# A change to a kernel

A Trainium2 kernel in raw Bass. Each change is traced through the code before it is run; then its result is given, and at the end why.

## The inputs

From the reference program:

~~~python
kernel_name = 'mk_gnn_resnorm_d2_gnn_r8_0d7f06'
~~~

The reference program's inputs, by name, type and shape:

~~~text
x: float32 [12500, 128]
src: int32 [212500]
dst: int32 [212500]
edge_attr_128: float32 [212500, 128]
L0_gnn_WQ: float32 [128, 128]
L0_gnn_WK: float32 [128, 128]
L0_gnn_WV: float32 [128, 128]
L0_gnn_WE: float32 [128, 128]
L0_gnn_bn_gamma: float32 [128]
L0_gnn_bn_beta: float32 [128]
L1_gnn_W: float32 [128, 128]
L1_gnn_att_src: float32 [128]
L1_gnn_att_dst: float32 [128]
L1_gnn_bias_gat: float32 [128]
L1_gnn_W1: float32 [128, 128]
L1_gnn_b1: float32 [128]
L1_gnn_g1: float32 [128]
L1_gnn_be1: float32 [128]
L1_gnn_W2: float32 [128, 128]
L1_gnn_b2: float32 [128]
L1_gnn_g2: float32 [128]
L1_gnn_be2: float32 [128]
~~~

## The kernel

This version passes the check below. Parts that the changes do not touch are left out, as marked.

~~~python
from contextlib import ExitStack
import concourse.bass as bass
from concourse import mybir
F32 = mybir.dt.float32
I32 = mybir.dt.int32
ALU = mybir.AluOpType
ACT = mybir.ActivationFunctionType
AX = mybir.AxisListType.X
P = 128
D = 128
H = 8
DH = D // H
N = 12500
E = 212500
G = 512
NG = -(-N // G)
NP = NG * G
T = G // P
CE = 512
K = CE // P
U, V = 8, 16
B = 8
STAGES = 3
NC = -(-(-(-E // CE)) // V) * V
CR = 104
CJ = NC // CR
W = 64
SG = N // NG
# ... lines 29 to 31 left out
SHIFTS = N // W + 1
# ... lines 33 to 43 left out
assert V % U == 0 and U == B and NG * SG == N and (NG - 5) % 4 == 0 and CR * CJ == NC and LAST <= P and NG % 2 == 1
WQ, WK, WV, WE, W1G, WM1, WM2 = range(7)
(GAMMA0, BETA0, ASRC, ADST, BGAT, B1, G1, BE1, B2, G2, BE2) = range(11)
class Steps:
    def __init__(self, eng, sem, start=0):
        self.eng, self.sem, self.start, self.n = eng, sem, start, 0
    def ordered(self, ins):
        self.n += 1
        ins.then_inc(self.sem, 1)
        self.eng.wait_ge(self.sem, self.start + self.n)
def alone(eng, passed):
    eng.sem_inc(passed, 1)
def lead(eng, sems, by):
    for sem in sems:
        eng.sem_inc(sem, by)
def counted(nc, ctx, m, name):
    m["used"].append(ctx.enter_context(nc.semaphore(name)))
    return m["used"][-1]
def over_groups(eng, body):
    with eng.Fori(0, NG // 2) as turn:
# ... lines 64 to 66 left out
def over_groups_ahead(eng, body, slots=2):
    with eng.Fori(0, (NG - 5) // slots) as turn:
# ... lines 69 to 71 left out
        body(g, g % slots)
def exists(g):
    return not isinstance(g, int) or g < NG
def over_chunks(eng, body, last, slots):
    turns = last // slots - 1
    with eng.Fori(0, turns) as turn:
        for u in range(slots):
            body(turn * slots + u, u, False)
    for c in range(turns * slots, last):
        body(c, c % slots, True)
def over_far_windows(eng, m, body):
    most = eng.value_load(m["base_row"][FAR_ROW:FAR_ROW + 1, NC:NC + 1], min_val=0, max_val=N - 1)
    with eng.If(most >= W):
        with eng.register() as visit:
            eng.reg_mov(visit, 0)
            def windows(c):
                reach = eng.value_load(m["base_row"][FAR_ROW:FAR_ROW + 1, bass.ds(c, 1)], min_val=0, max_val=N - 1)
                with eng.If(reach >= W):
                    with eng.Fori(1, reach // W + 1) as j:
                        eng.reg_add(visit, visit, 1)
                        body(c, j, eng.snap(visit, min_val=1, max_val=NC * SHIFTS))
            with eng.Fori(0, NC - 1) as c:
                windows(c)
            windows(NC - 1)
def window_base(nc, eng, m, c, j):
# ... lines 97 to 102 stand in the diff
    entry = ap[bass.ds(i, 1)]
    return entry.rearrange("a p k d -> p (a k) d") if len(ap.shape) == 4 else entry.rearrange("a p k -> p (a k)")
def before(i, slot, each, slots):
    return (i - slot) * (each // slots)
def landed(i, slot, each, slots):
    return before(i, slot, each, slots) + each
def build(nc, xt, xk, src_cols, dst_rows, dst_cols, edges, weights, vectors, out):
    with ExitStack() as ctx:
        def sb(name, shape, dt=F32):
            return ctx.enter_context(nc.sbuf_tensor(name, shape, dt))
        def dram(name, shape, dt=F32):
            return nc.dram_tensor(name, shape, dt, kind="Internal").ap()
        m = {}
        m["q_table"] = dram("q_table", [NP, D])
        m["kv_table"] = dram("kv_table", [NP, 2 * D])
        m["xl_table"] = dram("xl_table", [NP, ROW1])
        m["ad_row"] = dram("ad_row", [NP])
        m["x1t_table"] = dram("x1t_table", [P, NP])
        m["den_rows"] = dram("den_rows", [H, NP])
        m["inv_rows"] = dram("inv_rows", [H, NP])
        m["den_row1"] = dram("den_row1", [NP])
        m["inv_row1"] = dram("inv_row1", [NP])
        m["base_table"] = dram("base_table", [NC], I32)
        m["far_table"] = dram("far_table", [NC], I32)
        m["acc"] = sb("acc", [P, 2, NP])
        m["dst_local"] = sb("dst_local", [P, NC, K])
        m["base_row"] = sb("base_row", [P, NC + 1], I32)
# ... lines 130 to 135 left out
        m["passed"] = ctx.enter_context(nc.semaphore("passed"))
        m["rows_in"] = [ctx.enter_context(nc.semaphore(f"rows_in{i}")) for i in range(V)]
# ... lines 138 to 140 left out
        m["third"] = sb("third", [P, NP])
# ... lines 142 to 145 left out
def edges0(nc, m, xk, src_cols, dst_rows, dst_cols, edges, weights, vectors):
    with ExitStack() as ctx:
        sem = lambda name: counted(nc, ctx, m, name)
        sb = lambda name, shape, dt=F32: ctx.enter_context(nc.sbuf_tensor(name, shape, dt))
        ps = lambda name, shape: ctx.enter_context(nc.psum_tensor(name, shape, F32))
        acc = m["acc"]
# ... lines 152 to 158 left out
        rows = acc[0:CR, 0, 0:CJ * CE].rearrange("p (j e) -> p j e", e=CE)
        low = acc[0:CR, 0, CJ * CE:2 * CJ * CE].rearrange("p (j e) -> p j e", e=CE)
        rows_i = acc[0:CR, 0, 2 * CJ * CE:3 * CJ * CE].bitcast(I32).rearrange("p (j e) -> p j e", e=CE)
        cols_i = acc[:, 0, 3 * CJ * CE:3 * CJ * CE + NC * K].bitcast(I32).rearrange("p (c k) -> p c k", k=K)
        nodes_x = acc[:, 1, :].rearrange("p (g k q) -> p g k q", k=T, q=P)
# ... lines 164 to 177 left out
        kv_in = m["rows_in"][0:U]
# ... lines 179 to 181 left out
        mult, clear = sem("mult"), sem("cleared")
        idx = sb("idx", [P, 2, B * K], I32)
        eat = sb("eat", [P, 4, CE])
        qw = sb("qw", [W, 4, D])
        kv = sb("kv_g", [P, U, K, 2 * D])
# ... lines 187 to 197 left out
        block = ctx.enter_context(nc.Block())
        @block.sync
        def _(sp):
            sp.dma_start(rows_i, dst_rows.rearrange("(p j) e -> p j e", j=CJ)).then_inc(rows_in, 16)
            sp.dma_start(cols_i, dst_cols).then_inc(cols_in, 16)
            def load_src(first, i):
                sp.dma_start(idx[:, i], src_cols[:, bass.ds(first, B * K)]).then_inc(src_in[i], 16)
            def load_edges(c, u):
                sp.dma_start(eat[:, u % 4], edges[bass.ds(c, 1)].rearrange("a d e -> d (a e)")).then_inc(edge_in[u % 4], 16)
            def load_window(c, u):
                base = sp.value_load(m["base_row"][0:1, bass.ds(c, 1)], min_val=0, max_val=N - 1)
                sp.dma_start(qw[:, u % 4], m["q_table"][bass.ds(base, W), :]).then_inc(window_in[u % 4], 16)
            load_src(0, 0)
            load_src(B * K, 1)
# ... lines 212 to 220 left out
            sp.dma_start(m["base_row"][0:1, 0:NC], m["base_table"].unsqueeze(0)).then_inc(base_back, 16)
            sp.dma_start(m["base_row"][FAR_ROW:FAR_ROW + 1, 0:NC], m["far_table"].unsqueeze(0)).then_inc(base_back, 16)
            sp.dma_start(base_all_i[:], m["base_table"].partition_broadcast(P)).then_inc(base_back, 16)
# ... lines 224 to 233 left out
            for u in range(4):
                load_window(u, u)
            def body(c, v, peeled):
                sp.wait_ge(spread, c + 1 + LEAD)
                if not (peeled and c + 4 >= NC):
                    load_edges(c + 4, v)
                    load_window(c + 4, v)
                if v % B == 5 and not (peeled and c + 11 >= NC):
                    sp.wait_ge(kv_in[7], landed(c, v % U, 16 * K, U))
                    load_src((c - v) * K + (v // B + 2) * (B * K), v // B)
            over_chunks(sp, body, NC, V)
        @block.gpsimd
        def _(pool):
            nc.gpsimd.memset(m["ident"][:], 0.0).then_inc(ident_zero, 1)
            pool.wait_ge(ident_zero, 1)
            nc.gpsimd.affine_select(out=m["ident"][:], in_=m["ident"][:], compare_op=ALU.not_equal, fill=1.0,
                                    base=0, pattern=[[-1, P]], channel_multiplier=1).then_inc(made, 1)
            nc.gpsimd.iota(m["iota"][:], pattern=[[1, W]], base=0, channel_multiplier=0,
                           allow_small_or_imprecise_dtypes=True).then_inc(made, 1)
            nc.gpsimd.iota(m["shifts"][:], pattern=[[W, SHIFTS]], base=0, channel_multiplier=0,
# ... lines 254 to 256 left out
            nc.gpsimd.memset(acc[:, 0], 0.0).then_inc(clear, 1)
            def gather(c, v, last=False):
                u, i = v % U, v // B
                if u == 0:
                    pool.wait_ge(src_in[i], landed(c, v, 16, V))
                alone(pool, m["passed"])
                for k in range(-(-LAST // P) if last else K):
                    nc.gpsimd.indirect_dma_start(
                        out=kv[:, u, k], out_offset=None, in_=m["kv_table"],
                        in_offset=bass.IndirectOffsetOnAxis(ap=idx[:, i, u * K + k:u * K + k + 1],
# ... lines 267 to 269 left out
            for u in range(U):
                gather(u, u)
            def body(c, v, peeled):
                pool.wait_ge(summed, c + 1 + LEAD)
                gather(c + U, (v + U) % V, peeled and c + U == NC - 1)
            over_chunks(pool, body, NC - U, V)
# ... lines 276 to 278 left out
        def _(pe):
# ... lines 280 to 282 left out
            for g in range(NG):
                for piece, (first, end) in enumerate(XK_PIECES):
                    if g == first:
# ... lines 286 to 306 left out
            def spread_out(c, u, first=False):
                b = u % 2
                pe.wait_ge(edge_in[u % 4], landed(c, u % 4, 16, 4))
                if not first:
# ... lines 311 to 313 left out
                pe.wait_ge(window_in[u % 4], landed(c, u % 4, 16, 4))
# ... lines 315 to 330 left out
            def body(c, u, peeled):
                if not (peeled and c + 2 >= NC):
                    turn(c + 2, (u + 2) % U)
                if not (peeled and c + 1 >= NC):
                    spread_out(c + 1, (u + 1) % U)
                sum_up(c, u)
            over_chunks(pe, body, NC, U)
        @block.scalar
        def _(act):
            act.dma_start(m["w"][:], weights).then_inc(weights_in, 16)
            for piece, (first, end) in enumerate(XK_PIECES):
                act.dma_start(acc[:, 1, first * G:end * G], xk[:, first * G:end * G]).then_inc(xk_in[piece], 16)
# ... lines 343 to 357 left out
            def copy_out(c, u, first=False):
                b = u % 2
                act.wait_ge(turned, c + 1)
                if not first:
                    act.wait_ge(spread, c - 1 + LEAD)
                nc.scalar.copy(hott[:, b], ps_hott[0:W, b]).then_inc(copied, 1)
            def weigh(c, u, first=False):
                b = u % 2
                act.wait_ge(scored, c + 1)
                if not first:
                    act.wait_ge(summed, c - 1 + LEAD)
                nc.scalar.activation(pex[:, b].rearrange("p k (h d) -> p (k h) d", d=DH),
                                     score[:, b].unsqueeze(2).to_broadcast([P, K * H, DH]), ACT.Exp).then_inc(weighed, 1)
            copy_out(0, 0, True)
            copy_out(1, 1, True)
            weigh(0, 0, True)
            def body(c, u, peeled):
                if not (peeled and c + 2 >= NC):
                    copy_out(c + 2, (u + 2) % U)
                if not (peeled and c + 1 >= NC):
                    weigh(c + 1, (u + 1) % U)
            over_chunks(act, body, NC, U)
        @block.vector
        def _(dve):
# ... lines 382 to 384 left out
            do(nc.vector.tensor_scalar(low, rows, 0.0, FAR, ALU.is_lt, ALU.mult))
# ... lines 386 to 389 left out
            do(nc.vector.tensor_tensor(far_f[0:CR, :], far_f[0:CR, :], base_f[0:CR, :], ALU.subtract))
# ... lines 391 to 396 left out
            do(nc.vector.tensor_tensor(m["dst_local"][:], m["dst_local"][:],
                                       base_all[:].unsqueeze(2).to_broadcast([P, NC, K]), ALU.subtract))
            reach = far_row[FAR_ROW:FAR_ROW + 1]
            do(nc.vector.tensor_copy(reach[:, 0:NC], m["base_row"][FAR_ROW:FAR_ROW + 1, 0:NC]))
            do(nc.vector.tensor_reduce(reach[:, NC:NC + 1], reach[:, 0:NC], AX, ALU.max))
            do(nc.vector.tensor_copy(m["base_row"][FAR_ROW:FAR_ROW + 1, NC:NC + 1], reach[:, NC:NC + 1]))
# ... lines 403 to 405 left out
            def one_hot(c, u):
                nc.vector.tensor_tensor(hot[:, u % 4],
                                        m["dst_local"][:, bass.ds(c, 1), :].rearrange("p a k -> p (a k)")
                                        .unsqueeze(2).to_broadcast([P, K, W]),
                                        ps_iota.unsqueeze(1).to_broadcast([P, K, W]),
                                        ALU.is_equal).then_inc(hot_ready, 1)
            def attend(c, u):
# ... lines 413 to 416 left out
                dve.wait_ge(kv_in[u], landed(c, u, 16 * K, U) - short)
                nc.vector.tensor_tensor(prod[:].rearrange("p (k d) -> p k d", d=D), ps_q[:, b],
                                        kv[:, u, :, 0:D], ALU.mult).then_inc(mult, 1)
                dve.wait_ge(mult, c * 2 + 1)
                nc.vector.tensor_tensor(prod[:], prod[:], flat(ps_eh[:, b]), ALU.mult).then_inc(gated, 1)
                dve.wait_ge(gated, c + 1 + LEAD)
                nc.vector.tensor_reduce(score[:, b], prod[:].rearrange("p (h d) -> p h d", d=DH), AX,
                                        ALU.add).then_inc(mult, 1)
                dve.wait_ge(mult, c * 2 + 2)
                nc.vector.tensor_scalar(score[:, b], score[:, b], CLIP, -CLIP, ALU.min, ALU.max).then_inc(scored, 1)
            def value(c, u):
# ... lines 428 to 430 left out
                nc.vector.tensor_tensor(values, values, pex[:, b], ALU.mult).then_inc(valued, 1)
            def add_up(c, u):
                b = u % 2
                base = dve.value_load(m["base_row"][0:1, bass.ds(c, 1)], min_val=0, max_val=N - 1)
                window = acc[:, 0:2, bass.ds(base, W)]
                dve.wait_ge(summed, c + 1 + LEAD)
                dve.wait_ge(added, c + LEAD)
                nc.vector.tensor_tensor(window, window, ps_sum[:, b, 0:2 * W].rearrange("p (a w) -> p a w", w=W),
# ... lines 439 to 443 left out
            nc.vector.memset(acc[:, 1], ATTN_EPS).then_inc(clear, 1)
# ... lines 445 to 447 left out
            def body(c, u, peeled):
                if not (peeled and c + 3 >= NC):
                    one_hot(c + 3, (u + 3) % U)
                if not (peeled and c + 1 >= NC):
                    attend(c + 1, (u + 1) % U)
                add_up(c, u)
                if not (peeled and c + 1 >= NC):
                    value(c + 1, (u + 1) % U)
            over_chunks(dve, body, NC, U)
def far_windows0(nc, m, src_cols, edges):
    with ExitStack() as ctx:
        sem = lambda name: counted(nc, ctx, m, name)
        sb = lambda name, shape, dt=F32: ctx.enter_context(nc.sbuf_tensor(name, shape, dt))
        ps = lambda name, shape: ctx.enter_context(nc.psum_tensor(name, shape, F32))
# ... lines 462 to 475 left out
        block = ctx.enter_context(nc.Block())
        @block.sync
        def _(sp):
            def body(c, j, visit):
                sp.dma_start(idx[:], src_cols[:, at(c, K)]).then_inc(src_in, 16)
                base = window_base(nc, sp, m, c, j)
                sp.dma_start(qw[:], m["q_table"][bass.ds(base, W), :]).then_inc(edge_in, 16)
                sp.dma_start(eat[:], edges[bass.ds(c, 1)].rearrange("a d e -> d (a e)")).then_inc(edge_in, 16)
# ... lines 484 to 486 left out
        def _(pool):
            def body(c, j, visit):
                pool.wait_ge(src_in, visit * 16)
                alone(pool, m["passed"])
                for k in range(K):
                    nc.gpsimd.indirect_dma_start(
                        out=kv[:, k], out_offset=None, in_=m["kv_table"],
                        in_offset=bass.IndirectOffsetOnAxis(ap=idx[:, k:k + 1], axis=0)).then_inc(kv_in, 16)
# ... lines 495 to 520 left out
        def _(act):
            def body(c, j, visit):
                act.wait_ge(turned, visit)
                nc.scalar.copy(hott[:], ps_hott[0:W, :]).then_inc(copied, 1)
                act.wait_ge(scored, visit)
                nc.scalar.activation(pex[:].rearrange("p k (h d) -> p (k h) d", d=DH),
                                     score[:].unsqueeze(2).to_broadcast([P, K * H, DH]), ACT.Exp).then_inc(weighed, 1)
            over_far_windows(act, m, body)
        @block.vector
        def _(dve):
            dve.sem_inc(step, 4)
            def body(c, j, visit):
                do = Steps(dve, step, visit * 4).ordered
                do(nc.vector.tensor_tensor(nodes[:], m["iota"][:], m["shifts"][:, bass.ds(j, 1)].to_broadcast([P, W]),
                                           ALU.add))
                nc.vector.tensor_tensor(hot[:], m["dst_local"][:, bass.ds(c, 1), :].rearrange("p a k -> p (a k)")
                                        .unsqueeze(2).to_broadcast([P, K, W]),
                                        nodes[:].unsqueeze(1).to_broadcast([P, K, W]),
# ... lines 539 to 541 left out
                do(nc.vector.tensor_tensor(prod[:], ps_q[:], kv[:, :, 0:D], ALU.mult))
                do(nc.vector.tensor_tensor(prod[:], prod[:], ps_eh[:], ALU.mult))
# ... lines 544 to 547 left out
                nc.vector.tensor_tensor(values, values, pex[:], ALU.mult).then_inc(valued, 1)
                base = window_base(nc, dve, m, c, j)
                window = m["acc"][:, 0:2, bass.ds(base, W)]
                dve.wait_ge(summed, visit)
                nc.vector.tensor_tensor(window, window, ps_sum[:, 0:2 * W].rearrange("p (a w) -> p a w", w=W),
# ... lines 553 to 555 left out
def batch_norm_scale(nc, do, mv, rstd, scale, shift, gamma, beta):
    do(nc.vector.tensor_tensor(scale, rstd, gamma, ALU.mult))
    do(nc.vector.tensor_tensor(shift, mv[:, 0:1], scale, ALU.mult))
    return nc.vector.tensor_tensor(shift, beta, shift, ALU.subtract)
# ... lines 560 to 570 left out
def nodes0(nc, m, xt):
    with ExitStack() as ctx:
        sem = lambda name: counted(nc, ctx, m, name)
        sb = lambda name, shape, dt=F32: ctx.enter_context(nc.sbuf_tensor(name, shape, dt))
        ps = lambda name, shape: ctx.enter_context(nc.psum_tensor(name, shape, F32))
# ... lines 576 to 589 left out
        acc, third, vec, w = m["acc"], m["third"], m["vec"], m["w"]
        xt_in = [sem(f"xt_in{piece}") for piece in range(len(PIECES))]
        stats = sb("bn_slices", [P, NG, 6])
        mv, scale, shift = sb("bn_mv", [P, 2]), sb("bn_scale", [P, 1]), sb("bn_shift", [P, 1])
# ... lines 594 to 614 left out
        block = ctx.enter_context(nc.Block())
        den = sb("den0", [P, H * NP // P])
        def inverse_back(eng, heads):
            for piece, (first, end) in enumerate(PIECES):
                for h in heads:
                    eng.dma_start(acc[h * DH:(h + 1) * DH, 1, first * G:end * G],
                                  m["inv_rows"][h, first * G:end * G].partition_broadcast(DH)).then_inc(inv_in[piece], 16)
        @block.sync
        def _(sp):
            sp.dma_start(m["den_rows"], acc[0:P:DH, 1, :]).then_inc(den_out, 16)
            for piece, (first, end) in enumerate(PIECES):
                sp.dma_start(third[:, first * G:end * G], xt[:, first * G:end * G]).then_inc(xt_in[piece], 16)
# ... lines 627 to 633 left out
            def body(g, s):
# ... lines 635 to 638 left out
                sp.dma_start(m["ad_row"][at(g, G)].unsqueeze(0), ad[:, s]).then_inc(row_out[s], 16)
# ... lines 640 to 644 left out
        def _(pool):
            for piece, (first, end) in enumerate(PIECES):
                pool.wait_ge(xt_in[piece], 16)
                with pool.Fori(first, end) as g:
                    pool.wait_ge(divided, g + 1)
                    nc.gpsimd.tensor_tensor(acc[:, 0, at(g, G)], acc[:, 0, at(g, G)], third[:, at(g, G)],
# ... lines 651 to 654 left out
            nc.gpsimd.memset(acc[:, 1], 1.0).then_inc(ones_set, 1)
# ... lines 656 to 698 left out
        def _(act):
# ... lines 700 to 703 left out
            nc.scalar.copy(w1gt[:], ps_x1t[:, 0:D]).then_inc(wt_copied, 1)
            act.wait_ge(scale_ready, 1)
            def batch_norm(g, s):
                if not (isinstance(g, int) and g < 2):
                    act.wait_ge(y_ready, g - 1 + LEAD)
                nc.scalar.activation(hn[:, s], acc[:, 0, at(g, G)], ACT.Identity, bias=shift[:], scale=scale[:]).then_inc(hn_ready, 1)
# ... lines 710 to 716 left out
            def keep_x1t(g, s):
                act.wait_ge(x1_turned, g + 1 + LEAD)
                act.wait_ge(x1t_out[s], before(g, s, 16, 2) + DMA_LEAD)
                nc.scalar.copy(x1t[:, s], ps_x1t[:]).then_inc(x1t_ready, 1)
            def rows_out(g, s):
                act.wait_ge(rows_made, g + 1)
                act.wait_ge(row_out[s], before(g, s, 32, 2) + DMA_LEAD)
                nc.scalar.copy(xl[:, s], ps_xl[:, :, 0:ROW1])
                nc.scalar.copy(ad[:, s], ps_ad[0:1, :]).then_inc(row_ready, 1)
# ... lines 726 to 737 left out
        def _(dve):
# ... lines 739 to 741 left out
            def divide(g):
                part = acc[:, 0, at(g, G)]
                nc.vector.tensor_tensor(part, part, acc[:, 1, at(g, G)], ALU.mult).then_inc(divided, 1)
            def slice_stats(g):
                dve.wait_ge(h_ready, g + 1)
                nc.vector.bn_stats(stats[:, bass.ds(g, 1)].rearrange("p a s -> p (a s)"),
                                   acc[:, 0, at(g, SG)]).then_inc(counted_slices, 1)
            for piece, (first, end) in enumerate(PIECES):
                dve.wait_ge(inv_in[piece], 16 * H)
                if first == 0:
                    divide(0)
                with dve.Fori(max(first, 1), end) as g:
# ... lines 754 to 761 left out
            batch_norm_scale(nc, do, mv[:], dev[:], scale[:], shift[:],
# ... lines 763 to 768 left out
            do(nc.vector.tensor_tensor(wa_both[:], wa[:, 0:1].to_broadcast([P, P]), wa[:, 1:2].to_broadcast([P, P]), ALU.add))
            nc.vector.tensor_copy(logit[:, 0:1], wa[:, 0:1]).then_inc(wa_ready, 1)
            def add_x(g, s):
                dve.wait_ge(hn_ready, g + 1)
                nc.vector.tensor_tensor(y[:, s], hn[:, s], third[:, at(g, G)], ALU.add).then_inc(y_ready, 1)
# ... lines 774 to 776 left out
            def statistics(g, s):
                dve.wait_ge(ln_dev, g + 1)
                nc.vector.tensor_copy(lsc[:, s], lrs[:])
                nc.vector.scalar_tensor_tensor(lsh[:, s], lmv[:, :, 0], -1.0, lrs[:], ALU.mult,
                                               ALU.mult).then_inc(ln_ready, 1)
            def take(g):
# ... lines 783 to 785 left out
                nc.vector.tensor_copy(acc[:, 0, at(g, G)], ps_xlt[:]).then_inc(taken, 1)
                nc.vector.tensor_copy(logit[:], ps_logit[:]).then_inc(taken, 1)
                dve.wait_ge(taken, 2 * g + 2 + LEAD)
                nc.vector.scalar_tensor_tensor(third[:, at(g, G)], logit[:], SLOPE, logit[:], ALU.mult, ALU.max).then_inc(kept, 1)
            add_x(0, 0)
            add_x(1, 1)
            node_moments(0, 0)
            add_x(2, 0)
            statistics(0, 0)
            node_moments(1, 1)
            def body(g, s):
                if exists(g + 1):
                    statistics(g + 1, 1 - s)
                if exists(g + 3):
                    add_x(g + 3, 1 - s)
                if exists(g + 2):
                    node_moments(g + 2, s)
                take(g)
            over_groups_ahead(dve, body)
            dve.wait_ge(kept, NG + LEAD)
def edges1(nc, m, src_cols):
    with ExitStack() as ctx:
        sem = lambda name: ctx.enter_context(nc.semaphore(name))
        sb = lambda name, shape, dt=F32: ctx.enter_context(nc.sbuf_tensor(name, shape, dt))
        ps = lambda name, shape: ctx.enter_context(nc.psum_tensor(name, shape, F32))
        src_in = [sem(f"src1_in{i}") for i in range(2)]
        ad_in = [sem(f"ad_in{u}") for u in range(U)]
        xl_in = m["rows_in"]
        past = [16 * K * (NC // U) - (16 * (K - 1) if u == U - 1 else 0) if u < U else 0 for u in range(V)]
        summed_logit, leaky, off_ready, masked = sem("summed_logit"), sem("leaky"), sem("off_ready"), sem("masked")
# ... lines 816 to 822 stand in the diff
        ones = m["w"][:, WQ]
        raw = sb("raw", [P, 4, K, W])
# ... lines 825 to 832 stand in the diff
        lg, fade = ps_lg[:, :, 0:K * W].rearrange("p b (k w) -> p b k w", w=W), ps_lg[:, :, K * W:(K + 1) * W]
        ps_tops = ps("ps_tops", [P, 2, G])
# ... lines 835 to 859 stand in the diff
                sp.sem_clear(finished)
        @block.gpsimd
        def _(pool):
            def gather(c, u, last=False):
                if u % B == 0:
                    pool.wait_ge(src_in[u // B], landed(c, u, 16, V))
                alone(pool, m["passed"])
                for k in range(-(-LAST // P) if last else K):
                    nc.gpsimd.indirect_dma_start(
                        out=xg[:, u, k], out_offset=None, in_=m["xl_table"],
                        in_offset=bass.IndirectOffsetOnAxis(ap=idx[:, u // B, u % B * K + k:u % B * K + k + 1],
                                                            axis=0)).then_inc(xl_in[u], 16)
            for u in range(V):
                gather(u, u)
            def body(c, u, peeled):
                pool.wait_ge(summed, c + 1 + LEAD)
                gather(c + V, u, peeled and c + V == NC - 1)
            over_chunks(pool, body, NC - V, V)
        @block.tensor
        def _(pe):
            lead(pe, [summed], LEAD)
            def turn_top(c, u):
                pe.wait_ge(largest, c + 1)
                alone(pe, m["passed"])
                nc.tensor.transpose(ps_top[0:W, u % 2, 0:P], top[:, u % 2], m["ident"][:]).then_inc(turned, 1)
            def spread_max(c, u):
                pe.wait_ge(column, c + 1)
                nc.tensor.matmul(ps_max[:, u % 2, 0:W], col[:, u % 2:u % 2 + 1].to_broadcast([W, P]),
                                 m["ident"][0:W, 0:W], start=True, stop=True).then_inc(spread, 1)
            def sum_up(c, u):
                b = u % 2
                pe.wait_ge(slots_summed, c + 1)
                for k in range(K):
                    nc.tensor.matmul(ps_sum[:, b, 0:W], xg[:, u, k, 0:D], pw[:, b, k], start=(k == 0), stop=(k == K - 1))
                nc.tensor.matmul(ps_sum[:, b, W:2 * W], ones, pws[:, b], start=True, stop=True).then_inc(summed, 1)
            for c in range(3):
                turn_top(c, c)
                spread_max(c, c)
            turn_top(3, 3)
            sum_up(0, 0)
            def body(c, u, peeled):
                if not (peeled and c + 3 >= NC):
                    spread_max(c + 3, (u + 3) % V)
                if not (peeled and c + 4 >= NC):
                    turn_top(c + 4, (u + 4) % V)
                if not (peeled and c + 1 >= NC):
                    sum_up(c + 1, (u + 1) % V)
            over_chunks(pe, body, NC, V)
        @block.scalar
        def _(act):
# ... lines 910 to 921 stand in the diff
                    act.wait_ge(weighed, c - 3 + LEAD)
                act.wait_ge(ad_in[u % U], landed(c, u % U, 16, U))
                short = 16 * (K - -(-LAST // P)) if isinstance(c, int) and c == NC - 1 else 0
                act.wait_ge(xl_in[u], landed(c, u, 16 * K, V) + past[u] - short)
                for k in range(K):
                    last = nc.scalar.activation(raw[:, u % 4, k], adw[:, u % U], ACT.Identity, bias=xg[:, u, k, D:D + 1])
                last.then_inc(summed_logit, 1)
            for c in range(4):
                logits(c, c, True)
            weigh(0, 0, True)
            weigh(1, 1, True)
            logits(4, 4)
            def body(c, u, peeled):
                if not (peeled and c + 2 >= NC):
                    weigh(c + 2, (u + 2) % V)
                if not (peeled and c + 5 >= NC):
                    logits(c + 5, (u + 5) % V)
            over_chunks(act, body, NC, V)
        @block.vector
        def _(dve):
            nc.vector.memset(ones, 1.0).then_inc(set_up, 1)
            nc.vector.tensor_copy(ps_iota, m["iota"][:]).then_inc(set_up, 1)
            dve.wait_ge(set_up, 2)
            def find_off(c, u):
                t = raw[:, u % 4]
                dve.wait_ge(summed_logit, c + 1)
                nc.vector.scalar_tensor_tensor(lg[:, u % 4], t, SLOPE, t, ALU.mult, ALU.max).then_inc(leaky, 1)
                nc.vector.tensor_tensor(off[:], m["dst_local"][:, bass.ds(c, 1), :].rearrange("p a k -> p (a k)")
                                        .unsqueeze(2).to_broadcast([P, K, W]),
                                        ps_iota.unsqueeze(1).to_broadcast([P, K, W]),
                                        ALU.not_equal).then_inc(off_ready, 1)
            def mask(c, u):
                t = lg[:, u % 4]
                dve.wait_ge(off_ready, c + 1)
                dve.wait_ge(leaky, c + 1)
                nc.vector.scalar_tensor_tensor(t, off[:], MASKED, t, ALU.mult, ALU.add).then_inc(masked, 1)
            def find_top(c, u):
                dve.wait_ge(masked, c + 1)
                nc.vector.tensor_reduce(top[:, u % 2], lg[:, u % 4].rearrange("p k w -> p w k"), AX,
                                        ALU.max).then_inc(largest, 1)
            def max_column(c, u):
# ... lines 963 to 1005 stand in the diff
                find_top(c, c)
                if c == 2:
                    max_column(c, c)
# ... lines 1009 to 1025 stand in the diff
                if not done(1):
                    sum_slots(c + 1, (u + 1) % U)
                dve.wait_ge(added, c + 1)
            over_chunks(dve, body, NC, U)
def far_windows1(nc, m, src_cols):
    with ExitStack() as ctx:
        sem = lambda name: ctx.enter_context(nc.semaphore(name))
        sb = lambda name, shape, dt=F32: ctx.enter_context(nc.sbuf_tensor(name, shape, dt))
        ps = lambda name, shape: ctx.enter_context(nc.psum_tensor(name, shape, F32))
        ones_set = sem("far1_ones_set")
        src_in, ad_in, xl_in = sem("far1_src_in"), sem("far1_ad_in"), sem("far1_xl_in")
        summed_logit, largest, turned = sem("far1_summed_logit"), sem("far1_largest"), sem("far1_turned")
        column, spread, shifted = sem("far1_column"), sem("far1_spread"), sem("far1_shifted")
        weighed, summed, added, step = sem("far1_weighed"), sem("far1_summed"), sem("far1_added"), sem("far1_step")
        idx = sb("far1_idx", [P, K], I32)
        adw = sb("far1_adw", [P, W])
        xg = sb("far1_xg", [P, K, ROW1])
        nodes = sb("far1_nodes", [P, W])
        ones = sb("far1_ones", [P, P])
        lg, off, pw = sb("far1_lg", [P, K, W]), sb("far1_off", [P, K, W]), sb("far1_pw", [P, K, W])
        top, newm, drop, fade = (sb(f"far1_{n}", [P, W]) for n in ("top", "newm", "drop", "fade"))
        col = sb("far1_col", [W, 1])
        ps_top, ps_max, ps_sum = ps("far1_ps_top", [P, G]), ps("far1_ps_max", [P, G]), ps("far1_ps_sum", [P, CE])
        acc, third = m["acc"], m["third"]
        block = ctx.enter_context(nc.Block())
        @block.sync
        def _(sp):
            def body(c, j, visit):
                sp.dma_start(idx[:], src_cols[:, at(c, K)]).then_inc(src_in, 16)
                base = window_base(nc, sp, m, c, j)
                sp.dma_start(adw[:], m["ad_row"][bass.ds(base, W)].partition_broadcast(P)).then_inc(ad_in, 16)
# ... lines 1057 to 1059 left out
        def _(pool):
            def body(c, j, visit):
                pool.wait_ge(src_in, visit * 16)
                alone(pool, m["passed"])
                for k in range(K):
                    nc.gpsimd.indirect_dma_start(
                        out=xg[:, k], out_offset=None, in_=m["xl_table"],
                        in_offset=bass.IndirectOffsetOnAxis(ap=idx[:, k:k + 1], axis=0)).then_inc(xl_in, 16)
            over_far_windows(pool, m, body)
        @block.tensor
        def _(pe):
            pe.wait_ge(ones_set, 1)
            def body(c, j, visit):
# ... lines 1073 to 1076 left out
                nc.tensor.matmul(ps_max[:, 0:W], col[:].to_broadcast([W, P]), m["ident"][0:W, 0:W],
# ... lines 1078 to 1086 left out
        def _(act):
            def body(c, j, visit):
                act.wait_ge(ad_in, visit * 16)
                act.wait_ge(xl_in, visit * (16 * K))
                for k in range(K):
                    last = nc.scalar.activation(lg[:, k], adw[:], ACT.Identity, bias=xg[:, k, D:D + 1])
                last.then_inc(summed_logit, 1)
                base = window_base(nc, act, m, c, j)
                act.wait_ge(shifted, visit)
                nc.scalar.activation(fade[:], drop[:], ACT.Exp)
                nc.scalar.copy(third[:, bass.ds(base, W)], newm[:])
                nc.scalar.activation(pw[:], lg[:], ACT.Exp).then_inc(weighed, 1)
            over_far_windows(act, m, body)
        @block.vector
        def _(dve):
            nc.vector.memset(ones[:], 1.0).then_inc(ones_set, 1)
            dve.sem_inc(step, 6)
            def body(c, j, visit):
                do = Steps(dve, step, visit * 6).ordered
                do(nc.vector.tensor_tensor(nodes[:], m["iota"][:], m["shifts"][:, bass.ds(j, 1)].to_broadcast([P, W]),
                                           ALU.add))
                do(nc.vector.tensor_tensor(off[:], m["dst_local"][:, bass.ds(c, 1), :].rearrange("p a k -> p (a k)")
                                           .unsqueeze(2).to_broadcast([P, K, W]),
                                           nodes[:].unsqueeze(1).to_broadcast([P, K, W]), ALU.not_equal))
                dve.wait_ge(summed_logit, visit)
                do(nc.vector.scalar_tensor_tensor(lg[:], lg[:], SLOPE, lg[:], ALU.mult, ALU.max))
                do(nc.vector.scalar_tensor_tensor(lg[:], off[:], MASKED, lg[:], ALU.mult, ALU.add))
                nc.vector.tensor_reduce(top[:], lg[:].rearrange("p k w -> p w k"), AX, ALU.max).then_inc(largest, 1)
                dve.wait_ge(turned, visit)
                nc.vector.tensor_reduce(col[:], ps_top[0:W, 0:P], AX, ALU.max).then_inc(column, 1)
                base = window_base(nc, dve, m, c, j)
                running = third[:, bass.ds(base, W)]
                dve.wait_ge(spread, visit)
                do(nc.vector.tensor_tensor(newm[:], running, ps_max[:, 0:W], ALU.max))
                nc.vector.tensor_tensor(drop[:], running, newm[:], ALU.subtract)
                nc.vector.tensor_tensor(lg[:], lg[:], newm[:].unsqueeze(1).to_broadcast([P, K, W]),
                                        ALU.subtract).then_inc(shifted, 1)
                window = acc[:, 0:2, bass.ds(base, W)]
                dve.wait_ge(weighed, visit)
                do(nc.vector.tensor_tensor(window, window, fade[:].unsqueeze(1).to_broadcast([P, 2, W]), ALU.mult))
                dve.wait_ge(summed, visit)
                nc.vector.tensor_tensor(window, window, ps_sum[:, 0:2 * W].rearrange("p (a w) -> p a w", w=W),
# ... lines 1129 to 1131 left out
def nodes1(nc, m, out):
    with ExitStack() as ctx:
        sem = lambda name: ctx.enter_context(nc.semaphore(name))
        sb = lambda name, shape, dt=F32: ctx.enter_context(nc.sbuf_tensor(name, shape, dt))
        ps = lambda name, shape: ctx.enter_context(nc.psum_tensor(name, shape, F32))
        acc, vec, w = m["acc"], m["vec"], m["w"]
# ... lines 1138 to 1159 left out
        scale, shift, dev = sb("scale1", [P, 2]), sb("shift1", [P, 2]), sb("dev1", [P, 2])
# ... lines 1161 to 1167 left out
        block = ctx.enter_context(nc.Block())
        @block.sync
        def _(sp):
            lead(sp, [*out_stored], DMA_LEAD)
            sp.dma_start(m["den_row1"].unsqueeze(0), acc[0:1, 1, :]).then_inc(den_out, 16)
# ... lines 1173 to 1177 left out
            for piece, (first, end) in enumerate(PIECES):
                sp.dma_start(acc[:, 1, first * G:end * G],
                             m["inv_row1"][first * G:end * G].partition_broadcast(P)).then_inc(inv_in[piece], 16)
            def load(g, s):
                sp.dma_start(x1t[:, s], m["x1t_table"][:, at(g, G)]).then_inc(x1_in[s], 16)
            load(0, 0)
            load(1, 1)
            def body(g, s, ahead=True):
                if ahead:
                    sp.wait_ge(y_ready, g + 1 + LEAD)
                    load(g + 2, s)
# ... lines 1189 to 1228 left out
        def _(act):
            lead(act, [lin_out[0], normed], LEAD)
            act.wait_ge(bias_ready, 1)
            def bias_out(g, s):
                act.wait_ge(lin[0], g + 1 + LEAD)
                nc.scalar.activation(acc[:, 0, at(g, SG)], ps_lin[:, s, 0:SG], ACT.Identity,
# ... lines 1235 to 1237 left out
            def hidden(g, s):
                if not (isinstance(g, int) and g < 2):
                    act.wait_ge(lin[1], g - 1 + LEAD)
                nc.scalar.activation(r[:, s, 0:SG], acc[:, 0, at(g, SG)], ACT.Relu, bias=shift[:, 0:1],
# ... lines 1242 to 1244 left out
            def last_relu(g, s):
                if not (isinstance(g, int) and g < 2):
                    act.wait_ge(y_ready, g - 1 + LEAD)
                nc.scalar.activation(r[:, s], acc[:, 1, at(g, G)], ACT.Relu, bias=shift[:, 1:2],
# ... lines 1249 to 1264 left out
        def _(dve):
# ... lines 1266 to 1272 left out
            def divide(g, s):
                if not (isinstance(g, int) and g < 4):
                    dve.wait_ge(lin[0], g - 3 + LEAD)
                nc.vector.tensor_tensor(quot[:, s], acc[:, 0, at(g, SG)], acc[:, 1, at(g, SG)],
                                        ALU.mult).then_inc(divided, 1)
            def slice_stats(layer, g):
                dve.wait_ge(lin_out[layer], g + 1 + LEAD)
                nc.vector.bn_stats(stats[:, bass.ds(g, 1)].rearrange("p a s -> p (a s)"),
                                   acc[:, layer, at(g, SG)]).then_inc(stat[layer], 1)
            def scales(layer):
# ... lines 1283 to 1287 left out
                batch_norm_scale(nc, do,
                                 mv[:, layer], dev[:, layer:layer + 1], scale[:, layer:layer + 1], shift[:, layer:layer + 1],
# ... lines 1290 to 1296 left out
            def first(g, s):
# ... lines 1298 to 1300 left out
            over_groups_ahead(dve, first, 4)
            scales(0)
            def second_bias(g, s):
                dve.wait_ge(lin[1], g + 1 + LEAD)
                nc.vector.tensor_scalar(acc[:, 1, at(g, SG)], ps_lin[:, s, 0:SG], vec[:, B2:B2 + 1], None,
# ... lines 1306 to 1313 left out
            def add_x1(g, s):
                dve.wait_ge(h_ready, g + 1)
                dve.wait_ge(x1_in[s], landed(g, s, 16, 2))
                nc.vector.scalar_tensor_tensor(y[:, s], x1t[:, s], 2.0, r[:, s], ALU.mult, ALU.add).then_inc(y_ready, 1)
# ... lines 1318 to 1321 left out
            def statistics(g, s):
                dve.wait_ge(ln_dev, g + 1)
                nc.vector.tensor_copy(lsc[:, s], lrs[:])
                nc.vector.scalar_tensor_tensor(lsh[:, s], lmv[:, :, 0], -1.0, lrs[:], ALU.mult,
                                               ALU.mult).then_inc(ln_ready, 1)
# ... lines 1327 to 1339 left out
def kernel(**inputs):
# ... lines 1341 to 1345 left out
    x = np.pad(np.asarray(inputs["x"]), ((0, NP - N), (0, 0)))
# ... lines 1347 to 1363 left out
    return result.results[0]["out"][:N]
~~~

## The check

Each version is built for the chip and then run in the instruction-level simulator with its race detector on. The run must end, and the outputs must be finite and agree with the reference within bounds. A version can fail by a data race, a semaphore race, a deadlock, NaN or inf, wrong values, a read of memory that it has not written, or a refusal by the build. The simulator fills memory that was never written with NaN and refuses most reads of bytes that still belong to an earlier tile.

## Change 1, to the kernel above

~~~diff
--- before.py
+++ after.py
@@ -97,6 +97,12 @@
     base = eng.value_load(m["base_row"][0:1, bass.ds(c, 1)], min_val=0, max_val=N - 1)
     return nc.s_assert_within(base + j * W, 0, N - 1, skip_runtime_bounds_check_because="j*64 is at most the chunk's "
                               "largest destination less base[c]")
+def base_registers(eng, ctx, n, name):
+    return [ctx.enter_context(eng.register(name=f"{name}{i}")) for i in range(n)]
+def load_bases(eng, m, regs, c):
+    eng.load(regs, m["base_row"][0:1, bass.ds(c, len(regs))])
+def known_base(nc, eng, reg):
+    return nc.s_assert_within(eng.snap(reg), 0, N - 1, skip_runtime_bounds_check_because="a chunk's base is one of its destinations")
 def at(i, n):
     return bass.ds(i * n, n)
 def row(ap, i):
@@ -816,7 +822,7 @@
         largest, turned, column = sem("largest"), sem("max_turned"), sem("max_column")
         spread, max_step, shifted = sem("max_spread"), sem("max_step"), sem("shifted")
         weighed, summed, rescaled, added, set_up = sem("weighed1"), sem("summed1"), sem("rescaled"), sem("added1"), sem("set_up")
-        max_written, slots_summed = sem("max_written"), sem("slots_summed")
+        slots_summed = sem("slots_summed")
         idx = sb("idx1", [P, 2, B * K], I32)
         adw = sb("adw", [P, U, W])
         xg = sb("xg", [P, V, K, ROW1])
@@ -825,8 +831,7 @@
         off = sb("off", [P, K, W])
         top = sb("top", [P, 2, W])
         col = sb("col", [W, 2])
-        newm = sb("newm", [P, 2, W])
-        drop = sb("drop", [P, 2, W])
+        drop = sb("drop", [P, 4, W])
         pw = sb("pw", [P, 2, K, W])
         pws = sb("pws", [P, 2, W])
         ps_lg = ps("ps_lg", [P, 4, G])
@@ -835,25 +840,30 @@
         ps_top, ps_max = ps_tops[:, :, 0:P], ps_tops[:, :, P:P + W]
         ps_sum = ps("ps_sum1", [P, 2, CE // 2])
         ps_iota = ps("ps_iota1", [P, G])[:, 0:W]
+        regs = ctx.enter_context(ExitStack())
         block = ctx.enter_context(nc.Block())
         acc, third = m["acc"], m["third"]
         @block.sync
         def _(sp):
             def load_src(first, i):
                 sp.dma_start(idx[:, i], src_cols[:, bass.ds(first, B * K)]).then_inc(src_in[i], 16)
-            def load_window(c, u):
-                base = sp.value_load(m["base_row"][0:1, bass.ds(c, 1)], min_val=0, max_val=N - 1)
-                sp.dma_start(adw[:, u % U], m["ad_row"][bass.ds(base, W)].partition_broadcast(P)).then_inc(ad_in[u % U], 16)
+            bases = base_registers(sp, regs, U, "sp_base")
+            def load_window(u):
+                base = known_base(nc, sp, bases[u])
+                sp.dma_start(adw[:, u], m["ad_row"][bass.ds(base, W)].partition_broadcast(P)).then_inc(ad_in[u], 16)
             load_src(0, 0)
             load_src(B * K, 1)
+            load_bases(sp, m, bases, 0)
             for u in range(U):
-                load_window(u, u)
+                load_window(u)
             def body(c, u, peeled):
+                if u % U == 0 and not (peeled and c + U >= NC):
+                    load_bases(sp, m, bases, c + U)
                 sp.wait_ge(largest, c + 1)
                 if not (peeled and c + U >= NC):
-                    load_window(c + U, u)
-                if u % B == 4 and not (peeled and c + 12 >= NC):
-                    sp.wait_ge(xl_in[u + 3], landed(c, u, 16 * K, V) + past[u + 3])
+                    load_window(u % U)
+                if u % B == 0 and not (peeled and c + 2 * B >= NC):
+                    sp.wait_ge(xl_in[u + B - 1], landed(c, u, 16 * K, V) + past[u + B - 1])
                     load_src((c - u) * K + (u // B + 2) * (B * K), u // B)
             over_chunks(sp, body, NC, V)
             for finished in m["used"]:
@@ -910,12 +920,10 @@
             lead(act, [weighed], LEAD)
             def weigh(c, u, first=False):
                 b = u % 2
-                base = act.value_load(m["base_row"][0:1, bass.ds(c, 1)], min_val=0, max_val=N - 1)
                 act.wait_ge(shifted, c + 1)
                 if not first:
                     act.wait_ge(summed, c - 1 + LEAD)
-                nc.scalar.copy(third[:, bass.ds(base, W)], newm[:, b]).then_inc(max_written, 1)
-                nc.scalar.activation(fade[:, u % 4], drop[:, b], ACT.Exp)
+                nc.scalar.activation(fade[:, u % 4], drop[:, u % 4], ACT.Exp)
                 nc.scalar.activation(pw[:, b], lg[:, u % 4], ACT.Exp).then_inc(weighed, 1)
             def logits(c, u, first=False):
                 if not first:
@@ -963,43 +971,39 @@
                 b = u % 2
                 dve.wait_ge(turned, c + 1)
                 nc.vector.tensor_reduce(col[:, b:b + 1], ps_top[0:W, b, 0:P], AX, ALU.max).then_inc(column, 1)
-            def new_max(c, u, first=False):
-                b = u % 2
-                base = dve.value_load(m["base_row"][0:1, bass.ds(c, 1)], min_val=0, max_val=N - 1)
-                running = third[:, bass.ds(base, W)]
-                if not first:
-                    dve.wait_ge(max_written, c)
+            bases = base_registers(dve, regs, U + 2, "dve_base")
+            def new_max(c, u, j):
+                running = third[:, bass.ds(known_base(nc, dve, bases[j]), W)]
                 dve.wait_ge(spread, c + 1)
-                nc.vector.tensor_tensor(newm[:, b], running, ps_max[:, b, 0:W], ALU.max).then_inc(max_step, 1)
+                nc.vector.tensor_tensor(drop[:, u % 4], running, ps_max[:, u % 2, 0:W], ALU.subtract)
+                nc.vector.tensor_tensor(running, running, ps_max[:, u % 2, 0:W], ALU.max).then_inc(max_step, 1)
                 return running
             def shift(c, u, running):
-                b = u % 2
                 dve.wait_ge(max_step, c + 1)
-                nc.vector.tensor_tensor(drop[:, b], running, newm[:, b], ALU.subtract)
-                nc.vector.tensor_tensor(lg[:, u % 4], lg[:, u % 4], newm[:, b].unsqueeze(1).to_broadcast([P, K, W]),
+                nc.vector.tensor_tensor(lg[:, u % 4], lg[:, u % 4], running.unsqueeze(1).to_broadcast([P, K, W]),
                                         ALU.subtract).then_inc(shifted, 1)
             def sum_slots(c, u):
                 dve.wait_ge(weighed, c + 1 + LEAD)
                 nc.vector.tensor_reduce(pws[:, u % 2], pw[:, u % 2].rearrange("p k w -> p w k"), AX,
                                         ALU.add).then_inc(slots_summed, 1)
-            def rescale(c, u):
-                base = dve.value_load(m["base_row"][0:1, bass.ds(c, 1)], min_val=0, max_val=N - 1)
-                window = acc[:, 0:2, bass.ds(base, W)]
+            def rescale(c, u, j):
+                window = acc[:, 0:2, bass.ds(known_base(nc, dve, bases[j]), W)]
                 dve.wait_ge(weighed, c + 1 + LEAD)
-                nc.vector.tensor_tensor(window, window, fade[:, u % 4].unsqueeze(1).to_broadcast([P, 2, W]),
-                                        ALU.mult).then_inc(rescaled, 1)
+                nc.vector.scalar_tensor_tensor(window, fade[:, u % 4].unsqueeze(1).to_broadcast([P, 2, W]), 1.0, window,
+                                               ALU.min, ALU.mult).then_inc(rescaled, 1)
                 return window
             def add_up(c, u, window):
                 dve.wait_ge(rescaled, c + 1)
                 dve.wait_ge(summed, c + 1 + LEAD)
                 nc.vector.tensor_tensor(window, window, ps_sum[:, u % 2, 0:2 * W].rearrange("p (a w) -> p a w", w=W),
                                         ALU.add).then_inc(added, 1)
+            load_bases(dve, m, bases[0:2], 0)
             for c in range(2):
                 find_off(c, c)
                 mask(c, c)
                 find_top(c, c)
                 max_column(c, c)
-                shift(c, c, new_max(c, c, c == 0))
+                shift(c, c, new_max(c, c, c))
             for c in range(2, 4):
                 find_off(c, c)
                 mask(c, c)
@@ -1009,17 +1013,19 @@
             sum_slots(0, 0)
             def body(c, u, peeled):
                 done = lambda ahead: peeled and c + ahead >= NC
+                if u == 0:
+                    load_bases(dve, m, bases[0:U] if peeled else bases, c)
                 if not done(3):
                     max_column(c + 3, (u + 3) % U)
                 if not done(4):
                     find_off(c + 4, (u + 4) % U)
                 if not done(2):
-                    running = new_max(c + 2, (u + 2) % U)
+                    running = new_max(c + 2, (u + 2) % U, u + 2)
                 if not done(4):
                     mask(c + 4, (u + 4) % U)
                 if not done(2):
                     shift(c + 2, (u + 2) % U, running)
-                window = rescale(c, u)
+                window = rescale(c, u, u)
                 if not done(4):
                     find_top(c + 4, (u + 4) % U)
                 add_up(c, u, window)
~~~

### Trace

1. Hunks in order.
   - Helpers: `base_registers`, `load_bases` (one load of several registers from row 0 of `base_row`), `known_base` (snap plus bound).
   - Buffers: `max_written` and `newm` go; `drop` grows from 2 to 4 slots of W.
   - Sync: windows for `adw` use eight registers; the index reload moves from `u % B == 4` to `u % B == 0`.
   - Scalar: `weigh` loses the copy into `third` and reads `drop[:, u % 4]`.
   - Vector: `new_max` writes `drop` and updates `third` in place; `shift` subtracts `running`; `rescale` clamps `fade` at 1.0; ten registers are loaded at `u == 0`.

2. Sizes. E/CE = 415.04, so 416 chunks, and NC = 416, a multiple of V = 16. LAST = 212500 - 415*512 = 20, so the last chunk has one gather. The space change is 2W removed and 2W added, which is zero.

3. Vector registers. `over_chunks(dve, body, NC, U)` runs 51 turns, c = 0 to 407, then peels 408 to 415.
   - Prologue: `load_bases(dve, m, bases[0:2], 0)` gives bases 0 and 1 for `new_max(c, c, c)`.
   - At c = 0 the ten registers hold bases 0 to 9. Trip u uses register u for `rescale(c, u, u)` and u+2 for chunk c+2, so u = 7 uses register 9 for chunk 9.
   - At c = 400 registers hold 400 to 409.
   - At c = 408, peeled, eight hold 408 to 415. `new_max` stops at `done(2)`, so u is at most 5 and the register at most 7.
   - The last ten-register read ends at column 410 and the peeled one at column 416, inside NC+1. Every index meets its own chunk.

4. Sync registers. With V = 16 there are 25 turns and c = 400 to 415 peeled. The first load gives 0 to 7 for the eight opening windows. At c = 0 the load gives 8 to 15, and `load_window(u % U)` at c fetches c+8. At u = 8 the load takes c+8 again. At c = 400 it takes 408 to 415; at c = 408 the guard `c + U >= NC` skips it together with the windows. The snap is taken at each use, after the reload, so no stale value is carried. `adw` slot u is overwritten after `largest >= c+1`, which follows `logits(c)`.

5. Could the earlier index reload overwrite indices still needed, or hang? At c = 16t, u = 0, the wait is `xl_in[7]` at `landed(c, 0, 64, 16) + past[7]` = 64t + 64 + past: all four gathers of chunk 16t+7. That is the last user of `idx[:, 0]`, and the Pool issues its gathers in order. Gather 16t+7 was issued in the prologue for t = 0, or after `summed` of chunk 16t-9 otherwise, which needs no later Sync work. The reload starts at (c - u)*K + 64, chunk 16t+16. At u = 8 the slot is 15 and the chunks are 16t+24 on. The last reload is at c = 392, column 1632 = 408*4; c = 400 is skipped by `c + 2 * B >= NC`. Next increments of that semaphore come from chunk 16t+23, issued only after chunk 16t+7 was summed, so they cannot stand in for missing ones.

6. Does removing `max_written` leave `third` unordered? Its only wait was in `new_max`, and its only increment was the removed Scalar copy. In the new `weigh`, Scalar no longer touches `third`; Vector alone reads and writes it. The write carries `max_step`, and `shift` waits `max_step >= c+1` before reading it back. The next chunk's `new_max` comes after that wait, so an overlapping window reads the updated maximum.

7. Inside `new_max`, the subtraction reads `running` and the next instruction writes it. This is write-after-read on one engine. The Trainium skill describes the Vector queue as strict FIFO, and its warning concerns a read after a write. The first instruction writes only `drop`, which the second does not read. `drop` reaches Scalar behind `shifted`, carried by a later Vector instruction after `max_step` was awaited. For `drop` that order holds; the write after the read of `running` has no wait between its two instructions.

8. `drop` reuse: slot u%4 for chunk c+6 is written in trip c+4. Trip c+3 ended with `sum_slots(c + 4)`, which waited for `weighed` of chunk c+4, so chunk c+2's read of that slot is over.

9. PSUM banks. `ps_tops` bank b holds `ps_top` and `ps_max`. `new_max(c+2)` now reads bank c%2 twice. The next Tensor write to that bank is `turn_top(c + 4)`, which waits `largest >= c+5`; `find_top(c+4)` comes after `shift(c+2)`, which waited for `max_step`. Meanwhile `spread_max(c+3)` uses the other bank. The second read is covered.

10. Operand rules. `drop` and `running` take one PSUM input, `ps_max`. `shift` takes `lg` from PSUM and `running` from SBUF. `rescale` takes `fade` from PSUM and `window` from SBUF. All are fp32 and start at partition 0, so the two-PSUM-input and quadrant rules are met.

11. Arithmetic. Before: fade = exp(old - max(old, m)). Now: min(exp(old - m), 1). For old <= m the exponent is the same. For old > m the exponential is above 1 and is clamped to 1, which equals exp(0). The value of `pw` still uses the updated maximum. The results agree.

12. Can the exponential overflow? A node of the window with no edge in the chunk has m near `MASKED` plus a logit, so old - m is about -`MASKED`. With a strongly negative constant, exp gives +inf in `fade`. `fade` has one reader, the `ALU.min` with 1.0, which yields 1 before the multiplication, so no inf * 0 or NaN follows. `MASKED` is in a part left out. An infinity in that PSUM buffer is therefore possible; whether it counts as a fault on the way is not settled by the printed lines. No output receives it.

13. Build. The multi-register load and up to ten live registers on Vector are new; the Trainium skill does not say how many an engine offers. `regs` is entered before the block, so it outlives it.

14. Weighing. Indices and values close, and so do the orders, except the write-after-read of step 7. The riskiest new access is the in-place update of `third`; its read back in `shift` is closed by `dve.wait_ge(max_step, c + 1)`. The remaining doubt is the transient infinity in `fade`, contained by the clamp, followed by register supply. The forecast is a pass, with E as the main alternative.

Verdict before the run: it passes the check (chance of passing: 60 in 100).

### Result

The version produced NaN or inf.

~~~text
NonfiniteError: dt.float32@drop_set:[[256, 128], [1, 64]]_acted has 3968 nonfinite elements, 48.4375%
~~~

## Trying a fix

Step 12 found it. The 3968 nonfinite elements, 48.4375% of 128 by 64, are 31 whole columns of `Exp` over `drop`, refused as Scalar produces them. The `ALU.min` in `rescale` acts too late, so `drop` needs an exact bound at 0 before `shifted`.

~~~diff
--- before.py
+++ after.py
@@ -981,4 +981,5 @@
             def shift(c, u, running):
                 dve.wait_ge(max_step, c + 1)
+                nc.vector.tensor_scalar(drop[:, u % 4], drop[:, u % 4], 0.0, None, ALU.min)
                 nc.vector.tensor_tensor(lg[:, u % 4], lg[:, u % 4], running.unsqueeze(1).to_broadcast([P, K, W]),
                                         ALU.subtract).then_inc(shifted, 1)
~~~

`min(old - m, 0)` equals `old - max(old, m)`, so `Exp` stays at about 1 or below. The clamp follows the wait on `max_step`, whose increment comes from an instruction after the subtraction, and `shifted` comes from one after the clamp, which orders both sides. No buffer or semaphore count changes. The added read-after-write on `drop` is the new risk; a later fault in the reloads or registers may still be hidden. Chance of passing: 84 in 100.

The patched version passed the check.

The pass confirms that bounding `drop` before `Exp` removes the refusal; the patched version was not run on a chip. It cures the fault and keeps the in-place update of `third`, at the price of one more Vector instruction per chunk. The `ALU.min` in `rescale` is now redundant and could go. "31 whole columns" is a likely reading: the message gives only a count. The feared read-after-write and later faults did not show.

## Why change 1 failed

The rule comes from the stated check, by which a version fails by NaN or inf, and from the message, which names the activation's result: an intermediate counts too. Before the change, `drop` was `running` minus `newm`, the larger of `running` and `ps_max`, so the exponent was never above 0.

On a chip the clamp in the code would likely turn the overflow into 1, so only the checker objects. The Trainium skill's ScalarE page gives Exp of +Inf as +Inf, but that is not the case of a finite input that overflows. Not run.

The trace in hindsight. Step 12 reached the cause and then let it go: whether the infinity "counts as a fault on the way is not settled by the printed lines". The check lists "NaN or inf" among the failures besides asking that the outputs be finite, and the run shows that this covers a non-finite activation result. Step 14 kept the infinity as the remaining doubt, but assumed without checking that containment by the clamp was enough for a pass.

The printed code pointed to it beforehand: `mask` adds `MASKED` to every slot of a node with no edge, and an `ALU.min` with 1.0 is only needed because the exponent may be positive. The value of `MASKED` is not printed, but masking under a maximum works only with a strongly negative one.

Step 11 compares the two forms after the clamp only, so its agreement says nothing of the intermediate. Step 13's doubt about registers was not the fault: the patched version keeps `base_registers(dve, regs, U + 2, "dve_base")` and passes. The counts of steps 3, 4 and 5 hold on a recount.

To carry over. When a change moves a maximum out of an exponent and clamps after the Exp, work out the largest exponent a masked entry can give: under a check that forbids inf on the way, a later `min` does not save it.
